# Moving the K and Q stack loads to the ScalarE queue, a fourth score bank in the last step, and a reworked softmax row sum for the last half

A Trainium2 kernel in raw Bass, reviewed for correctness before it was run.

## The reference

~~~python
import numpy as np
import jax
import jax.numpy as jnp
def _softmax(x, axis=-1):
    return jax.nn.softmax(x, axis=axis)
def _gelu(x):
    return jax.nn.gelu(x, approximate=True)
def _silu(x):
    return jax.nn.silu(x)
def _sigmoid(x):
    return jax.nn.sigmoid(x)
def _layernorm(x, axis=-1, eps=1e-05):
    m = jnp.mean(x, axis=axis, keepdims=True)
    v = jnp.var(x, axis=axis, keepdims=True)
    return (x - m) / jnp.sqrt(v + eps)
def _scatter_add(tgt, idx, src, axis=0):
    return tgt.at[idx].add(src)
def _segment_sum(src, seg, n):
    return jax.ops.segment_sum(src, seg, n)
kernel_name = 'mk_adaln_ffn_d1_seqx_r2_d1fd78'
def setup_inputs(seed: int=0):
    np.random.seed(seed)
    _w = jnp.asarray
    def _rec_inputs():
        import jax
        import jax.numpy as jnp
        _rk = jax.random.key(seed)
        x = 7.22e-05 + 1 * jax.random.normal(jax.random.fold_in(_rk, 1), (8, 512, 1024), jnp.float32)
        _lenS = 512 - jax.random.randint(jax.random.fold_in(_rk, 7), (8,), 0, max(1, 512 // 4) + 1, jnp.int32)
        _lenS2 = 512 - jax.random.randint(jax.random.fold_in(_rk, 8), (8,), 0, max(1, 512 // 4) + 1, jnp.int32)
        cond_2048 = jax.random.bernoulli(jax.random.fold_in(_rk, 11), 0.8975, (8, 1024)).astype(jnp.float32)
        return (x, cond_2048)
    x, cond_2048 = _rec_inputs()
    def _L0_cond_setup():
        import jax, jax.numpy as jnp
        import numpy as np
        import math
        D_MODEL = 512
        NUM_HEAD = 16
        NEG_INF = -1e+30
        key = jax.random.key(seed)
        k_x, k_m, k_q, k_k, k_v = jax.random.split(key, 5)
        B, C, T = (4, D_MODEL, 1024)
        x = jax.random.normal(k_x, (B, C, T), dtype=jnp.float32)
        mask = (jax.random.uniform(k_m, (B, T)) < 0.9).astype(jnp.float32)
        limit = math.sqrt(6.0 / (C + C))
        Wq = jax.random.uniform(k_q, (C, C), minval=-limit, maxval=limit, dtype=jnp.float32)
        Wk = jax.random.uniform(k_k, (C, C), minval=-limit, maxval=limit, dtype=jnp.float32)
        Wv = jax.random.uniform(k_v, (C, C), minval=-limit, maxval=limit, dtype=jnp.float32)
        b = jnp.zeros((1,), dtype=jnp.float32)
        return {'x': x, 'mask': mask, 'Wq': Wq, 'Wk': Wk, 'Wv': Wv, 'b': b}
    _L0_cond_all = _L0_cond_setup()
    _L0_cond_in = {k: v for k, v in _L0_cond_all.items() if k in ('Wq', 'Wk', 'Wv', 'b')}
    del _L0_cond_all
    def _L0_ffn_setup():
        import jax, jax.numpy as jnp
        import numpy as np
        EPS = 1e-07
        def per_token_quant_int8(x, eps=EPS):
            absmax = jnp.max(jnp.abs(x), axis=-1, keepdims=True)
            scale = jnp.maximum(absmax, eps) / 127.0
            q = jnp.clip(jnp.round(x / scale), -128, 127).astype(jnp.int8)
            return (q, scale)
        key = jax.random.key(seed)
        k1, k2, k3, k4 = jax.random.split(key, 4)
        B, S, IN, OUT = (4, 2048, 1024, 1024)
        x = jax.random.normal(k1, (B, S, IN), dtype=jnp.float32)
        weight = jax.random.randint(k2, (OUT, IN), -127, 128, dtype=jnp.int32).astype(jnp.int8)
        w_scale = jax.random.uniform(k3, (OUT, 1), dtype=jnp.float32) * 0.01 + 0.0001
        bias = jax.random.normal(k4, (OUT,), dtype=jnp.float32)
        return {'x': x, 'weight': weight, 'w_scale': w_scale, 'bias': bias}
    _L0_ffn_all = _L0_ffn_setup()
    _L0_ffn_in = {k: v for k, v in _L0_ffn_all.items() if k in ('weight', 'w_scale', 'bias')}
    del _L0_ffn_all
    return {'x': x, 'cond_2048': cond_2048, 'L0_cond_Wq': _L0_cond_in['Wq'], 'L0_cond_Wk': _L0_cond_in['Wk'], 'L0_cond_Wv': _L0_cond_in['Wv'], 'L0_cond_b': _L0_cond_in['b'], 'L0_ffn_weight': _L0_ffn_in['weight'], 'L0_ffn_w_scale': _L0_ffn_in['w_scale'], 'L0_ffn_bias': _L0_ffn_in['bias']}
def reference(x, cond_2048, L0_cond_Wq, L0_cond_Wk, L0_cond_Wv, L0_cond_b, L0_ffn_weight, L0_ffn_w_scale, L0_ffn_bias):
    import jax
    import jax.numpy as jnp
    def _L0_cond_ref(x, mask, Wq, Wk, Wv, b):
        import jax, jax.numpy as jnp
        import numpy as np
        import math
        D_MODEL = 512
        NUM_HEAD = 16
        NEG_INF = -1e+30
        B, C, T = x.shape
        H = NUM_HEAD
        Dh = C // H
        def proj(W):
            y = jnp.einsum('oc,bct->bto', W, x)
            return y.reshape(B, T, H, Dh).transpose(0, 2, 1, 3)
        Q, K, V = (proj(Wq), proj(Wk), proj(Wv))
        att = jnp.einsum('bhqd,bhkd->bhqk', Q, K) * (1.0 / math.sqrt(Dh))
        att = att + b[0]
        m = mask[:, None, None, :]
        att = att * m + (1.0 - m) * NEG_INF
        att = jax.nn.softmax(att, axis=-1)
        y = jnp.einsum('bhqk,bhkd->bhqd', att, V)
        y = y.transpose(0, 2, 1, 3).reshape(B, T, C)
        return y.transpose(0, 2, 1)
    def _L0_ffn_ref(x, weight, w_scale, bias):
        import jax, jax.numpy as jnp
        import numpy as np
        EPS = 1e-07
        def per_token_quant_int8(x, eps=EPS):
            absmax = jnp.max(jnp.abs(x), axis=-1, keepdims=True)
            scale = jnp.maximum(absmax, eps) / 127.0
            q = jnp.clip(jnp.round(x / scale), -128, 127).astype(jnp.int8)
            return (q, scale)
        q, in_scale = per_token_quant_int8(x)
        acc = jnp.einsum('bsk,nk->bsn', q, weight, preferred_element_type=jnp.int32)
        out = acc.astype(jnp.float32) * in_scale * w_scale[:, 0] + bias
        return out.astype(jnp.float16)
    x = x + _L0_ffn_ref(_L0_cond_ref(x, cond_2048, L0_cond_Wq, L0_cond_Wk, L0_cond_Wv, L0_cond_b), L0_ffn_weight, L0_ffn_w_scale, L0_ffn_bias)
    return x
_drawn_inputs = setup_inputs
def setup_inputs(seed=0):
    import zlib
    import numpy as np
    out = dict(_drawn_inputs(seed))
    spreads = {}
    factors = {}
    for name, (base, spread) in spreads.items():
        noise = np.random.default_rng([zlib.crc32(name.encode()), seed]).standard_normal(out[name].shape)
        drawn = base * np.exp(spread * noise) if base else spread * noise
        out[name] = jnp.asarray(drawn.astype(out[name].dtype))
    for name, factor in factors.items():
        out[name] = (out[name] * factor).astype(out[name].dtype)
    return out
~~~

## The kernel before

This version passed the check below.

Parts that the change does not touch are left out, as marked.

~~~python
from contextlib import ExitStack
import concourse.bass as bass
from concourse import mybir
ALU = mybir.AluOpType
ACT = mybir.ActivationFunctionType
AX_X = mybir.AxisListType.X
F32 = mybir.dt.float32
F32R = mybir.dt.float32r
BF16 = mybir.dt.bfloat16
F16 = mybir.dt.float16
I8 = mybir.dt.int8
I32 = mybir.dt.int32
P = 128
B, C, T = 8, 512, 1024
H, DH = 16, 32
GH = P // DH
G = H // GH
STEPS = B * G
CT = C // P
TT = T // P
N = 512
QH = T // N
NEG = -1e30
LIFT = 2.0 ** 33
EPS = 1e-07
MAGIC = 1.5 * 2.0 ** 23
ROW_BIAS = 3 * DH
ROW_MAX = ROW_BIAS + 2
ROWS = ROW_MAX + 2
UNITS = QH * TT * GH
PAIRS = GH * TT
CHUNK = PAIRS // 2
LOADS_K, LOADS_Q = 16 * 5, 16 * 3
RING = 8
PAIRS_OF_TILES = ((0, 1), (2, 3), (6, 5))
FIRST, ADDED = 4, (1, 3, 7, 5)
ADDS = len(ADDED)
FREED = {FIRST: 1, **{tile: k + 1 for k, tile in enumerate(ADDED)}}
READ_BY = {a: i for i, (a, b) in enumerate(PAIRS_OF_TILES)}
SUMMED_BY = {b: i for i, (a, b) in enumerate(PAIRS_OF_TILES)}
LAST = STEPS - 1
LAST_ADDS = TT - 3
LAST_ADD_UNITS = [40, 44, 48, 51, 57]
OWN = 20
EARLY = (UNITS - OWN) // 2
SUMS_1, TURN_Q, FFN, SUMS_0 = 23, 47, 51, 55
EXTRAS = (SUMS_1, TURN_Q, FFN, SUMS_0)
USES = [use for t in range(1, UNITS, 2) for use in ((("max", t), ("extra", t)) if t in EXTRAS else (("max", t),))]
PLACE = {use: i for i, use in enumerate(USES)}
SCORES = 3
MAX_ROWS = 16
GROUPS = 3 * TT
STAGES = 2 * CT
PROJECTED = GROUPS * B
def wait(eng, sem, value):
    if not isinstance(value, int) or value > 0:
        eng.wait_ge(sem, value)
def score_bank(t):
    return (t - (t > SUMS_1)) % SCORES
def score_before(t):
    if t == SUMS_1 + 1:
        return t - 1
    return t - 4 if SUMS_1 + 1 < t < SUMS_1 + 1 + SCORES else t - SCORES
def max_of_slot(s, t):
    return (s + 1, (t - OWN) // 2) if t >= OWN else (s, (t + UNITS - OWN) // 2)
def has_max(t, ahead):
    return ahead or t < OWN
def load_q(eng, qk_d, q_stack, s, par, half, k, loaded):
    part = (0, 0, 1)[k]
    rows = qk_d[part][bass.ds(s * P, P), half * N:(half + 1) * N].rearrange("(h r) t -> r h t", h=GH)
    eng.dma_start(q_stack[par][k * DH:(k + 1) * DH, half, :, :].bitcast(F32), rows).then_inc(loaded[par], 16)
def load_k(eng, qk_d, k_stack, s, par, k, loaded):
    part = (2, 3, 2)[k]
    rows = qk_d[part][bass.ds(s * P, P), :].rearrange("(h r) t -> r h t", h=GH)
    eng.dma_start(k_stack[par][k * DH:(k + 1) * DH, :, :].bitcast(F32), rows).then_inc(loaded[par], 16)
def load_bias(eng, bias_d, k_stack, s, par, part, loaded):
    row = bias_d[part][bass.ds(s, 1), :].rearrange("o (h t) -> o h t", h=1).to_broadcast([1, GH, T])
    eng.dma_start(k_stack[par][ROW_BIAS + part:ROW_BIAS + part + 1, :, :].bitcast(F32), row).then_inc(loaded[par], 16)
def set_rows(nc, q_stack, k_stack, stack_set):
    nc.gpsimd.memset(k_stack[ROW_BIAS:ROWS, :, :].bitcast(F32), 1.0).then_inc(stack_set, 1)
    nc.gpsimd.memset(q_stack[ROW_BIAS:ROWS, :, :, :].bitcast(F32), LIFT).then_inc(stack_set, 1)
def row_max(pe, ring, q_stack, k_stack, par, pair, half, rowmax_done):
    chunk, h, qt = pair // CHUNK, pair // GH % GH, pair % GH
    mm = pe.matmul(ring[:, half * N:(half + 1) * N], q_stack[par][0:ROW_MAX, chunk, h, qt * P:(qt + 1) * P],
                   k_stack[par][0:ROW_MAX, h, half * N:(half + 1) * N], start=True, stop=True)
    if half == 1:
        mm.then_inc(rowmax_done, 1)
def reduce_max(nc, dve, ring, neg_max, s, pair, rowmax_done, neg_max_done, doubled):
    dve.wait_ge(rowmax_done, PAIRS * s + pair + 1)
    nc.vector.tensor_reduce(neg_max[:, pair // CHUNK, pair % CHUNK:pair % CHUNK + 1], ring[:, :],
                            AX_X, ALU.max, negate=True).then_inc(neg_max_done, 1)
    if pair % CHUNK == CHUNK - 1:
        dve.wait_ge(neg_max_done, PAIRS * s + pair + 1)
        nc.vector.tensor_copy(neg_max[:, pair // CHUNK, CHUNK:2 * CHUNK], neg_max[:, pair // CHUNK, 0:CHUNK]).then_inc(doubled, 1)
def turn_max(pe, buf, neg_max, ident, s, chunk, doubled, maxT_done):
    pe.wait_ge(doubled, 2 * s + chunk + 1)
    pe.transpose(buf[0:2 * CHUNK, 0:P], neg_max[:, chunk, :], ident[:, :]).then_inc(maxT_done, 1)
def high_max(nc, act, buf, max_parts, marks, s, chunk, maxT_done, max_rows, max_hi_done):
    act.wait_ge(maxT_done, 2 * s + chunk + 1)
    wait(act, max_rows[chunk], MAX_ROWS * s)
    nc.scalar.activation(max_parts[:, chunk, :], buf[0:2 * CHUNK, 0:P], ACT.Identity, scale=marks[:, 1:2]).then_inc(max_hi_done, 1)
def low_max(nc, dve, buf, max_parts, marks, s, chunk, max_hi_done, max_lo_done):
    dve.wait_ge(max_hi_done, 2 * s + chunk + 1)
    nc.vector.scalar_tensor_tensor(max_parts[:, chunk, :], buf[0:2 * CHUNK, 0:P], marks[:, 0:1],
                                   max_parts[:, chunk, :].bitcast(F32), ALU.mult, ALU.subtract).then_inc(max_lo_done, 1)
def store_max(sp, q_stack, max_parts, par, chunk, max_rows):
    dst = q_stack[par][ROW_MAX:ROW_MAX + 2, chunk, :, :]
    sp.dma_start(dst.bitcast(F32), max_parts[:, chunk, :].bitcast(F32)).then_inc(max_rows[chunk], 16)
def project(nc, x, mask, wqT, wkT, wvT, qk_d, v_d, bias_d, cond_b, fw, wT, ws_rep, fb_rep, w_scale, f_bias,
            banks, ring, q_stack, k_stack, neg_max, max_parts, marks, ident, v_out, v_stored,
# ... lines 111 to 113 left out
    QHI, QLO, KHI, KLO = range(4)
    with ExitStack() as ctx:
        sb = lambda name, shape, dt: ctx.enter_context(nc.sbuf_tensor(name, shape, dt))
        sem = lambda name: sems.enter_context(nc.semaphore(name))
# ... lines 118 to 159 left out
        V_BANKS = tuple((bank + SCORES - TT) % SCORES for bank in range(SCORES))
        TURN_BANK = banks[7]
        TURN_AFTER = CHUNK + 2
        TURN_STORE = TURN_AFTER * 4 // (3 * CT)
# ... lines 164 to 457 left out
def attend(nc, x, qk_d, v_d, bias_d, fw, ws_rep, fb_rep, out,
# ... lines 459 to 462 left out
    with ExitStack() as ctx:
        sb = lambda name, shape, dt: ctx.enter_context(nc.sbuf_tensor(name, shape, dt))
        sem = lambda name: sems.enter_context(nc.semaphore(name))
# ... lines 466 to 475 left out
        floor = sb("floor", [P, 1], F32)
        scale = sb("scale", [P, 1], F32)
        inv_scale = sb("inv_scale", [P, 1], F32)
        prod = sb("prod", [P, 2, N], F32)
        half16 = sb("half16", [P, 2, N], F16)
        ident16 = sb("ident16", [P, P], BF16)
        ones = sb("ones", [P, DH], F32)
        magic = sb("magic", [P, 2], F32)
        score = banks[0:SCORES]
        pv = banks[7]
        res = v_out[:, :, :].rearrange("p a c -> p (a c)")
        const_set = sem("const_set")
        ident16_set = sem("ident16_set")
        zeroed = sem("zeroed")
        res_loaded = sem("res_loaded")
        out_stored = sem("out_stored")
        score_done = sem("score_done")
        pv_done = sem("pv_done")
        sum_done = sem("sum_done")
# ... lines 495 to 505 left out
        scale_done = sem("scale_done")
        inv_done = sem("inv_done")
        rounded = sem("rounded")
        q_done = sem("q_done")
        prod_done = sem("prod_done")
        acc_done = sem("acc_done")
        pair_begun = sem("pair_begun")
        pair_done = [sem(f"pair_done{i}") for i in range(len(PAIRS_OF_TILES))]
        half_done = sem("half_done")
        last_added = sem("last_added")
        last_rounded = sem("last_rounded")
        last_q_done = sem("last_q_done")
        last_half_done = sem("last_half_done")
        last_res_done = sem("last_res_done")
        res_done = sem("res_done")
        def halves_before(s, half):
            return QH * s + half
        def ring_of(par, use):
            return ring[(len(USES) * par + PLACE[use]) % 2]
# ... lines 525 to 537 left out
        def _(sp):
            def store_out(s, half):
                sp.wait_ge(res_done, 2 * s + half + 1)
                sp.dma_start(out[bass.ds(s * P, P), half * N:(half + 1) * N],
                             res[:, half * N:(half + 1) * N]).then_inc(out_stored, 16)
            def step(s, par, prev=True, ahead=True):
                first = isinstance(s, int) and s == 0
                if ahead and not first:
                    sp.wait_ge(score_done, UNITS * s)
                    for k in range(3):
                        load_k(sp, qk_d, k_stack, s + 1, 1 - par, k, k_loaded)
                    for part in range(2):
                        load_bias(sp, bias_d, k_stack, s + 1, 1 - par, part, k_loaded)
                if not isinstance(s, int) or s >= 2:
                    store_out(s - 2, 1)
                if ahead:
                    if first:
                        for i in range(2):
                            sp.wait_ge(v_stored[i], 16 * B * TT // 2)
                    wait(sp, pv_done, QH * TT * s)
                    sp.dma_start(v_in[:, 1 - par, :, :], v_d[bass.ds(s + 1, 1)].rearrange("o p a c -> (o p) a c")).then_inc(v_loaded[1 - par], 16)
                sp.wait_ge(max_lo_done, 2 * s + 2)
                store_max(sp, q_stack, max_parts, par, 1, max_rows)
                sp.wait_ge(score_done, UNITS * s + UNITS // 2)
                if ahead:
                    for k in range(3):
                        load_q(sp, qk_d, q_stack, s + 1, 1 - par, 1, k, q2_loaded)
                if ahead and not (isinstance(s, int) and s + 2 >= STEPS):
                    for k in range(3):
                        load_q(sp, qk_d, q_stack, s + 2, par, 0, k, q1_loaded)
                if prev:
                    wait(sp, out_stored, 32 * (s - 1))
                    sp.dma_start(res[:, :], x[bass.ds((s - 1) * P, P), :]).then_inc(res_loaded, 16)
                if ahead:
                    sp.wait_ge(max_lo_done, 2 * s + 3)
                    store_max(sp, q_stack, max_parts, 1 - par, 0, max_rows)
                if prev:
                    store_out(s - 1, 0)
            sp.wait_ge(proj_done, PROJECTED)
# ... lines 577 to 584 left out
            store_out(LAST - 1, 1)
            sp.wait_ge(out_stored, 32 * LAST)
            sp.dma_start(res[:, :], x[LAST * P:STEPS * P, :]).then_inc(res_loaded, 16)
            store_out(LAST, 0)
            sp.wait_ge(last_res_done, 1)
            sp.dma_start(out[LAST * P:STEPS * P, N:2 * N], res[:, N:2 * N]).then_inc(out_stored, 16)
            sp.wait_ge(out_stored, 32 * STEPS)
        @block.tensor
        def _(pe):
# ... lines 594 to 600 left out
            def wait_ring(s, use):
                kind, t = use
                if kind == "max":
                    own, pair = max_of_slot(s, t)
                    pe.wait_ge(neg_max_done, PAIRS * own + pair + 1)
                elif t in (SUMS_1, SUMS_0):
                    wait(pe, sums_out, 2 * s + (t == SUMS_0))
                    if not isinstance(s, int) or s + (t == SUMS_0) < STEPS:
                        pe.wait_ge(max_lo_done, 2 * s + (2 if t == SUMS_1 else 3))
                elif t == TURN_Q:
                    pe.wait_ge(qT_out, s)
                else:
                    pe.wait_ge(prod_done, 2 * s)
            def take_ring(s, par, use):
                if isinstance(s, int) and (s < 0 or s == 0 and PLACE[use] < 2):
                    pe.wait_ge(neg_max_done, EARLY)
                else:
                    back, i = s, PLACE[use] - 2
                    while True:
# ... lines 620 to 623 left out
                        i -= 2
                    wait_ring(back, USES[i])
                return ring_of(par, use)
            def scores(s, par, t):
                half, kt, h = t // (TT * GH), t // GH % TT, t % GH
                if isinstance(s, int) and s == 0 and t < SCORES:
                    pe.wait_ge(v_done, B * TT - SCORES + 1 + t)
                if t % (UNITS // 2) == 0:
                    pe.wait_ge(max_rows[half], MAX_ROWS * (s + 1))
                wait(pe, exp_done, UNITS * s + score_before(t) + 1)
                pe.matmul(score[score_bank(t)][:, :], k_stack[par][0:ROWS, h, kt * P:(kt + 1) * P],
                          q_stack[par][0:ROWS, half, h, :], start=True, stop=True).then_inc(score_done, 1)
            def next_max(s, par, t):
                own, pair = max_of_slot(s, t)
                stack = 1 - par if t >= OWN else par
                if t % 2 == 0:
                    if isinstance(own, int) and (own, pair) == (1, 0):
                        pe.wait_ge(stack_set, 4)
                    if pair == 0:
                        pe.wait_ge(k_loaded[stack], LOADS_K * uses(own, stack))
                        pe.wait_ge(q1_loaded[stack], LOADS_Q * uses(own, stack))
                    if pair == CHUNK:
                        pe.wait_ge(q2_loaded[stack], LOADS_Q * uses(own, stack))
                    buf = take_ring(s, par, ("max", t + 1))
                else:
                    buf = ring_of(par, ("max", t))
                row_max(pe, buf, q_stack, k_stack, stack, pair, t % 2, rowmax_done)
            def weigh(s, par, kt):
                half = kt // TT
                pe.wait_ge(exp_done, UNITS * s + GH * (kt + 1))
                if kt == 0:
                    pe.wait_ge(v_loaded[par], 16 * uses(s, par))
                if kt % TT == 0:
                    wait(pe, y_raw_done, 2 * s + half)
                for h in range(GH):
                    mm = pe.matmul(pv[h * DH:(h + 1) * DH, :], v_in[:, par, kt % TT, h * DH:(h + 1) * DH],
                                   probs[:, kt % RING, h, :], start=(kt % TT == 0), stop=(kt % TT == TT - 1))
                mm.then_inc(pv_done, 1)
            def sum_rows(s, half, buf):
                if isinstance(s, int) and (s, half) == (0, 0):
                    pe.wait_ge(const_set, 3)
                pe.wait_ge(acc_done, ADDS * halves_before(s, half) + ADDS)
                for h in range(GH):
                    mm = pe.matmul(buf[h * DH:(h + 1) * DH, 0:N], ones[:, :], acc[:, half, h, :], start=True, stop=True)
                mm.then_inc(sum_done, 1)
            def sum_last(buf):
                pe.wait_ge(last_added, LAST_ADDS)
                for h in range(GH):
                    pe.matmul(buf[h * DH:(h + 1) * DH, 0:N], ones[:, :], acc[:, 1, h, :], start=True, stop=False)
                for h in range(GH):
                    pe.matmul(buf[h * DH:(h + 1) * DH, 0:N], ones[:, :], probs[:, TT - 2, h, :], start=False, stop=False)
                weigh(LAST, LAST % 2, QH * TT - 1)
                for h in range(GH):
                    mm = pe.matmul(buf[h * DH:(h + 1) * DH, 0:N], ones[:, :], probs[:, TT - 1, h, :], start=False, stop=True)
                mm.then_inc(sum_done, 1)
            def turn_q(s, buf):
                if isinstance(s, int) and s == 0:
                    pe.wait_ge(ident16_set, 1)
                    pe.wait_ge(fw_done, 1)
                pe.wait_ge(q_done, s + 1)
                if isinstance(s, int) and s == LAST:
                    pe.wait_ge(last_q_done, 1)
                buf16 = buf[:, :].bitcast(BF16)
                for tt in range(TT):
                    tr = pe.transpose(buf16[:, tt * P:(tt + 1) * P], q_int[:, tt * P:(tt + 1) * P], ident16[:, :])
                tr.then_inc(qT_done, 1)
            def ffn(s, buf):
                pe.wait_ge(qT_out, s + 1)
                for half in range(2):
                    cols = slice(half * N, (half + 1) * N)
                    for tt in range(TT):
                        mm = pe.matmul(buf[:, cols], qT[:, tt, :], fw[:, tt, cols], start=(tt == 0), stop=(tt == TT - 1))
                    mm.then_inc(ffn_done, 1)
            def step(s, par, prev=True, ahead=True):
                for t in range(UNITS):
                    scores(s, par, t)
                    if has_max(t, ahead):
                        next_max(s, par, t)
                    if t == GH - 1 and prev:
                        weigh(s - 1, 1 - par, QH * TT - 1)
                    if t % GH == (GH - 1 if ahead or t < OWN else GH - 2) and t > GH:
                        weigh(s, par, t // GH - 1)
                    use = ("extra", t)
                    if t == SUMS_1:
                        buf = take_ring(s, par, use)
                        turn_max(pe, buf[:, N:2 * N], neg_max, ident, s, 1, doubled, maxT_done)
                        if prev:
                            sum_rows(s - 1, 1, buf)
                    if t == SUMS_0:
                        buf = take_ring(s, par, use)
                        if ahead:
                            turn_max(pe, buf[:, N:2 * N], neg_max, ident, s + 1, 0, doubled, maxT_done)
                        sum_rows(s, 0, buf)
                    if t == TURN_Q and prev:
                        turn_q(s - 1, take_ring(s, par, use))
                    if t == FFN and prev:
                        ffn(s - 1, take_ring(s, par, use))
            all_steps(pe, step)
            sum_last(take_ring(STEPS, STEPS % 2, ("extra", SUMS_1)))
            turn_q(LAST, take_ring(STEPS, STEPS % 2, ("extra", TURN_Q)))
            ffn(LAST, take_ring(STEPS, STEPS % 2, ("extra", FFN)))
        @block.scalar
        def _(act):
            def exps(s, t):
                half, kt, h = t // (TT * GH), t // GH % TT, t % GH
                if h == 0:
                    wait(act, pv_done, QH * TT * s + t // GH - RING + 1)
                    before = halves_before(s, half) - 1
                    if kt in FREED:
                        wait(act, acc_done, ADDS * before + FREED[kt])
                    elif kt in READ_BY:
                        wait(act, pair_done[READ_BY[kt]], 16 * (before + 1))
                    else:
                        wait(act, sum_done, before + 1)
                act.wait_ge(score_done, UNITS * s + t + 1)
                nc.scalar.activation(probs[:, kt, h, :], score[score_bank(t)][:, :], ACT.Exp).then_inc(exp_done, 1)
            def take_y(s, half):
                act.wait_ge(pv_done, QH * TT * s + (half + 1) * TT)
                wait(act, y_done, 2 * (s - 1) + half + 1)
                nc.scalar.activation(y_raw[:, half, :], pv[:, :], ACT.Copy).then_inc(y_raw_done, 1)
            def round_rows(s, cols=slice(0, T)):
                if s == 0:
                    act.wait_ge(const_set, 3)
                act.wait_ge(inv_done, s + 1)
                nc.scalar.activation(y[:, cols], y[:, cols], ACT.Identity, bias=magic[:, 0:1], scale=inv_scale[:, 0:1]).then_inc(rounded, 1)
            def make_ints(s, cols=slice(0, T)):
                act.wait_ge(rounded, s + 1)
                wait(act, qT_done, s)
                nc.scalar.activation(q_int[:, cols], y[:, cols], ACT.Identity, bias=magic[:, 1:2]).then_inc(q_done, 1)
            def step(s, par, prev=True, ahead=True):
                for t in range(UNITS):
                    exps(s, t)
                    if t == 3 and prev:
                        take_y(s - 1, 1)
                    if t == SUMS_1:
                        high_max(nc, act, ring_of(par, ("extra", SUMS_1))[:, N:2 * N], max_parts, marks, s, 1, maxT_done, max_rows, max_hi_done)
                    if t == 35:
                        take_y(s, 0)
                    if t == 39 and prev:
                        round_rows(s - 1)
                    if t == 43 and prev:
                        make_ints(s - 1)
# ... lines 766 to 774 left out
        def _(dve):
            dve.wait_ge(proj_done, PROJECTED)
            for i in range(2):
                dve.wait_ge(part_stored[i], 16 * B * STAGES)
            nc.vector.memset(ones[:, :], 1.0).then_inc(const_set, 1)
            nc.vector.memset(magic[:, 0:1], MAGIC).then_inc(const_set, 1)
            nc.vector.memset(magic[:, 1:2], -MAGIC).then_inc(const_set, 1)
            def recip(s, half, buf):
                dve.wait_ge(sum_done, 2 * s + half + 1)
                wait(dve, recip_done, 2 * s + half)
                nc.vector.transpose(sums_turned[:, :, :].rearrange("p b c -> p (b c)"), buf[:, 0:N]).then_inc(sums_out, 1)
                dve.wait_ge(sums_out, 2 * s + half + 1)
                wait(dve, factor_done, 2 * s + half)
                nc.vector.reciprocal(recips[:, :], sums_turned[:, :, 0]).then_inc(recip_done, 1)
            def spread(s, half):
                dve.wait_ge(recip_done, 2 * s + half + 1)
                wait(dve, y_done, 2 * (s - 1) + half + 1)
                nc.vector.transpose(factor[:, half, :].rearrange("p (b c) -> p b c", c=DH),
                                    recips[:, :].rearrange("p (b o) -> p b o", o=1).to_broadcast([P, N // DH, DH])).then_inc(factor_done, 1)
            def take_absmax(s, half):
                dve.wait_ge(y_done, 2 * s + half + 1)
                nc.vector.tensor_reduce(absmax[:, half:half + 1], y[:, half * N:(half + 1) * N], AX_X, ALU.max,
                                        apply_absolute_value=True).then_inc(absmax_done, 1)
            def take_floor(s):
                dve.wait_ge(absmax_done, 2 * s + 1)
                nc.vector.tensor_scalar(floor[:, :], absmax[:, 0:1], EPS, None, ALU.max).then_inc(floor_done, 1)
            def scales(s):
                dve.wait_ge(absmax_done, 2 * s + 2)
                dve.wait_ge(floor_done, s + 1)
                wait(dve, prod_done, 2 * s)
                nc.vector.tensor_scalar(scale[:, :], absmax[:, 1:2], floor[:, 0:1], 1.0 / 127.0, ALU.max, ALU.mult).then_inc(scale_done, 1)
                dve.wait_ge(scale_done, s + 1)
                nc.vector.reciprocal(inv_scale[:, :], scale[:, :]).then_inc(inv_done, 1)
            def add_last(k):
                dve.wait_ge(exp_done, UNITS * LAST + GH * (TT + k + 1))
                if k == 1:
                    dve.wait_ge(sum_done, 2 * LAST)
                    first = probs[:, 0, :, :]
                else:
                    dve.wait_ge(last_added, k - 1)
                    first = acc[:, 1, :, :]
                nc.vector.tensor_tensor(acc[:, 1, :, :], first, probs[:, k, :, :], ALU.add).then_inc(last_added, 1)
            def normalise_last():
                dve.wait_ge(factor_done, 2 * STEPS)
                dve.wait_ge(pv_done, QH * TT * STEPS)
                dve.wait_ge(q_done, LAST)
                nc.vector.tensor_tensor(y[:, N:2 * N], pv[:, :], factor[:, 1, :], ALU.mult).then_inc(y_done, 1)
            def round_last():
                dve.wait_ge(inv_done, STEPS)
                nc.vector.tensor_scalar(y[:, N:2 * N], y[:, N:2 * N], inv_scale[:, 0:1], MAGIC, ALU.mult, ALU.add).then_inc(last_rounded, 1)
                dve.wait_ge(last_rounded, 1)
                dve.wait_ge(qT_done, LAST)
                nc.vector.tensor_scalar(q_int[:, N:2 * N], y[:, N:2 * N], -MAGIC, None, ALU.add).then_inc(last_q_done, 1)
            def finish_last():
                dve.wait_ge(prod_done, 2 * STEPS)
                nc.vector.tensor_tensor(half16[:, 1, :], prod[:, 1, :], fb_rep[:, N:2 * N], ALU.add).then_inc(last_half_done, 1)
                dve.wait_ge(last_half_done, 1)
                dve.wait_ge(res_loaded, 16 * STEPS)
                nc.vector.tensor_tensor(res[:, N:2 * N], res[:, N:2 * N], half16[:, 1, :], ALU.add).then_inc(last_res_done, 1)
            def take_qT(s, buf):
                dve.wait_ge(qT_done, s + 1)
                wait(dve, ffn_done, 2 * s)
                nc.vector.tensor_copy(qT[:, :, :].rearrange("p a b -> p (a b)"), buf[:, :].bitcast(BF16)[:, 0:T]).then_inc(qT_out, 1)
            def scale_product(s, half, buf):
                dve.wait_ge(ffn_done, 2 * s + half + 1)
                wait(dve, half_done, 2 * (s - 1) + half + 1)
                nc.vector.scalar_tensor_tensor(prod[:, half, :], buf[:, half * N:(half + 1) * N], scale[:, 0:1],
                                               ws_rep[:, half * N:(half + 1) * N], ALU.mult, ALU.mult).then_inc(prod_done, 1)
            def step(s, par, prev=True, ahead=True):
                for t in range(UNITS):
# ... lines 845 to 849 left out
                    if t == SUMS_1 and prev:
                        recip(s - 1, 1, ring_of(par, ("extra", SUMS_1)))
                    if t == SUMS_1 + 4 and prev:
                        spread(s - 1, 1)
                        take_absmax(s - 1, 0)
                        take_floor(s - 1)
                    if t == 35 and prev:
                        take_absmax(s - 1, 1)
                        scales(s - 1)
                    if not ahead and t in LAST_ADD_UNITS:
                        add_last(LAST_ADD_UNITS.index(t) + 1)
                    if t == TURN_Q and prev:
                        take_qT(s - 1, ring_of(par, ("extra", TURN_Q)))
                    if t == FFN and prev:
                        for half in range(2):
                            scale_product(s - 1, half, ring_of(par, ("extra", FFN)))
                    if t == SUMS_0 and ahead:
                        low_max(nc, dve, ring_of(par, ("extra", SUMS_0))[:, N:2 * N], max_parts, marks, s + 1, 0, max_hi_done, max_lo_done)
                    if t == SUMS_0:
                        recip(s, 0, ring_of(par, ("extra", SUMS_0)))
# ... lines 870 to 885 left out
        def _(pool):
# ... lines 887 to 893 left out
            nc.gpsimd.affine_select(out=ident16[:, :], in_=ident16[:, :], compare_op=ALU.not_equal, fill=1.0, base=0,
                                    pattern=[[-1, P]], channel_multiplier=1).then_inc(ident16_set, 1)
            def begin_pair(s, half, i):
                a, b = PAIRS_OF_TILES[i]
                pool.wait_ge(pv_done, QH * TT * s + half * TT + b + 1)
                if a > b:
                    pool.wait_ge(exp_done, UNITS * s + GH * (half * TT + a + 1))
                pool.sem_inc(pair_begun, 1)
                pool.dma_start(probs[:, b, :, :], probs[:, a, :, :], accum_op=ALU.add).then_inc(pair_done[i], 16)
            def add(s, half, k):
                tile = ADDED[k]
                if tile in SUMMED_BY:
                    pool.wait_ge(pair_done[SUMMED_BY[tile]], 16 * (halves_before(s, half) + 1))
                if k == 0:
                    pool.wait_ge(exp_done, UNITS * s + GH * (half * TT + FIRST + 1))
                    wait(pool, sum_done, halves_before(s, half) - 1)
                    first = probs[:, FIRST, :, :]
                else:
                    if tile not in SUMMED_BY:
                        pool.wait_ge(exp_done, UNITS * s + GH * (half * TT + tile + 1))
                    pool.wait_ge(acc_done, ADDS * halves_before(s, half) + k)
                    first = acc[:, half, :, :]
                nc.gpsimd.tensor_tensor(acc[:, half, :, :], first, probs[:, tile, :, :], ALU.add).then_inc(acc_done, 1)
            def normalise(s, half):
                pool.wait_ge(factor_done, 2 * s + half + 1)
                pool.wait_ge(y_raw_done, 2 * s + half + 1)
                if half == 0:
                    wait(pool, q_done, s)
                nc.gpsimd.tensor_tensor(y[:, half * N:(half + 1) * N], y_raw[:, half, :], factor[:, half, :],
                                        ALU.mult).then_inc(y_done, 1)
            def finish(s, half):
                cols = slice(half * N, (half + 1) * N)
                pool.wait_ge(prod_done, 2 * s + half + 1)
                nc.gpsimd.tensor_tensor(half16[:, half, :], prod[:, half, :], fb_rep[:, cols], ALU.add).then_inc(half_done, 1)
                pool.wait_ge(half_done, 2 * s + half + 1)
                pool.wait_ge(res_loaded, 16 * (s + 1))
                nc.gpsimd.tensor_tensor(res[:, cols], res[:, cols], half16[:, half, :], ALU.add).then_inc(res_done, 1)
            def step(s, par, prev=True, ahead=True):
                if prev:
# ... lines 933 to 936 left out
                if prev:
                    normalise(s - 1, 0)
                begin_pair(s, 0, 1)
                add(s, 0, 0)
                if prev:
                    normalise(s - 1, 1)
                begin_pair(s, 0, 2)
                for k in range(1, 4):
                    add(s, 0, k)
                if ahead:
                    begin_pair(s, 1, 0)
                    begin_pair(s, 1, 1)
                    add(s, 1, 0)
                if prev:
                    finish(s - 1, 0)
                if ahead:
                    begin_pair(s, 1, 2)
                if prev:
                    finish(s - 1, 1)
# ... lines 956 to 961 left out
def program(nc, x, mask, wqT, wkT, wvT, cond_b, wT, w_scale, f_bias, out):
    x = x.rearrange("b c t -> (b c) t")
    out = out.rearrange("b c t -> (b c) t")
    qk_d = [nc.dram_tensor(f"qk_part{i}", [B * C, T], F32, kind="Internal").ap() for i in range(4)]
    v_d = nc.dram_tensor("v_steps", [STEPS, P, TT, P], F32, kind="Internal").ap()
    bias_d = [nc.dram_tensor(f"bias_part{i}", [STEPS, T], F32, kind="Internal").ap() for i in range(2)]
    with ExitStack() as ctx:
        fw = ctx.enter_context(nc.sbuf_tensor("fw", [P, TT, T], BF16))
        ws_rep = ctx.enter_context(nc.sbuf_tensor("ws_rep", [P, T], F32))
        fb_rep = ctx.enter_context(nc.sbuf_tensor("fb_rep", [P, T], F32))
        q_stack = [ctx.enter_context(nc.sbuf_tensor(f"q_stack{i}", [P, QH, GH, N], F32R)) for i in range(2)]
        k_stack = [ctx.enter_context(nc.sbuf_tensor(f"k_stack{i}", [P, GH, T], F32R)) for i in range(2)]
        neg_max = ctx.enter_context(nc.sbuf_tensor("neg_max", [P, 2, 2 * CHUNK], F32))
        max_parts = ctx.enter_context(nc.sbuf_tensor("max_parts", [2 * CHUNK, 2, P], F32R))
        marks = ctx.enter_context(nc.sbuf_tensor("marks", [2 * CHUNK, 2], F32))
        ident = ctx.enter_context(nc.sbuf_tensor("ident", [P, P], F32))
        v_out = ctx.enter_context(nc.sbuf_tensor("v_out", [P, 2, C], F32))
        v_in = ctx.enter_context(nc.sbuf_tensor("v_in", [P, 2, TT, P], F32))
        score = [ctx.enter_context(nc.psum_tensor(f"score{i}", [P, N], F32)) for i in range(SCORES)]
        ring = [ctx.enter_context(nc.psum_tensor(f"ring{i}", [P, 2 * N], F32)) for i in range(2)]
        pv = ctx.enter_context(nc.psum_tensor("pv", [P, N], F32))
        banks = score + [buf[:, half * N:(half + 1) * N] for buf in ring for half in range(2)] + [pv]
        stack_set, rowmax_done, neg_max_done, ident_set, doubled, maxT_done, max_hi_done, max_lo_done, proj_done, v_done, fw_done = (
            ctx.enter_context(nc.semaphore(name)) for name in
            ("stack_set", "rowmax_done", "neg_max_done", "ident_set", "doubled", "maxT_done", "max_hi_done", "max_lo_done",
             "proj_done", "v_done", "fw_done"))
        k_loaded, q1_loaded, q2_loaded, max_rows, v_stored, v_loaded, part_stored = (
            [ctx.enter_context(nc.semaphore(f"{name}{i}")) for i in range(2)]
# ... lines 990 to 998 left out
def kernel(x, cond_2048, L0_cond_Wq, L0_cond_Wk, L0_cond_Wv, L0_cond_b, L0_ffn_weight, L0_ffn_w_scale, L0_ffn_bias):
# ... lines 1000 to 1010 left out
    for name, a in laid_out.items():
        a = np.ascontiguousarray(a)
        arrays[name] = a
        aps.append(nc.dram_tensor(name, a.shape, mybir.dt.from_np(a.dtype), kind="ExternalInput").ap())
    aps.append(nc.dram_tensor("out", (B, C, T), F32, kind="ExternalOutput").ap())
# ... lines 1016 to 1019 left out
~~~

## The change

The change takes the per-step K and Q loads off the SP queue and issues them from ScalarE at fixed units, so that SP is left with bias, V, max-row, residual and output traffic. In the last step the ring's second half is no longer needed for row maxima, so it joins the score rotation as a fourth bank. The last half's row sum no longer runs as a chain of VectorE adds. Two DMA pair additions fold tiles 0 and 2 into tiles 1 and 3, and TensorE accumulates the remaining tiles through the ones matrix, starting before the step ends.

~~~diff
--- before.py
+++ after.py
@@ -38,30 +38,31 @@
 FREED = {FIRST: 1, **{tile: k + 1 for k, tile in enumerate(ADDED)}}
 READ_BY = {a: i for i, (a, b) in enumerate(PAIRS_OF_TILES)}
 SUMMED_BY = {b: i for i, (a, b) in enumerate(PAIRS_OF_TILES)}
 LAST = STEPS - 1
-LAST_ADDS = TT - 3
-LAST_ADD_UNITS = [40, 44, 48, 51, 57]
 OWN = 20
 EARLY = (UNITS - OWN) // 2
 SUMS_1, TURN_Q, FFN, SUMS_0 = 23, 47, 51, 55
 EXTRAS = (SUMS_1, TURN_Q, FFN, SUMS_0)
 USES = [use for t in range(1, UNITS, 2) for use in ((("max", t), ("extra", t)) if t in EXTRAS else (("max", t),))]
 PLACE = {use: i for i, use in enumerate(USES)}
 SCORES = 3
+LOAD_K, LOAD_Q1, LOAD_Q0 = (0, 3, 7), (32, 36, 40), (44, 48, 52)
 MAX_ROWS = 16
 GROUPS = 3 * TT
 STAGES = 2 * CT
 PROJECTED = GROUPS * B
 def wait(eng, sem, value):
     if not isinstance(value, int) or value > 0:
         eng.wait_ge(sem, value)
-def score_bank(t):
+def score_bank(s, t):
+    if isinstance(s, int) and s == LAST and t > SUMS_1:
+        return (t - SUMS_1 - 1 + SCORES) % (SCORES + 1)
     return (t - (t > SUMS_1)) % SCORES
-def score_before(t):
-    if t == SUMS_1 + 1:
-        return t - 1
-    return t - 4 if SUMS_1 + 1 < t < SUMS_1 + 1 + SCORES else t - SCORES
+def score_before(s, t):
+    earlier = [(i - UNITS, score_bank(None, i)) for i in range(UNITS)] + [(i, score_bank(s, i)) for i in range(t)]
+    used = [i for i, bank in earlier if bank == score_bank(s, t)]
+    return used[-1] if used else None
 def max_of_slot(s, t):
     return (s + 1, (t - OWN) // 2) if t >= OWN else (s, (t + UNITS - OWN) // 2)
 def has_max(t, ahead):
     return ahead or t < OWN
@@ -481,8 +482,10 @@
         ident16 = sb("ident16", [P, P], BF16)
         ones = sb("ones", [P, DH], F32)
         magic = sb("magic", [P, 2], F32)
         score = banks[0:SCORES]
+        last_use = (len(USES) * (LAST % 2) + PLACE["extra", SUMS_0]) % 2
+        score = score + [ring[last_use][:, N:2 * N]]
         pv = banks[7]
         res = v_out[:, :, :].rearrange("p a c -> p (a c)")
         const_set = sem("const_set")
         ident16_set = sem("ident16_set")
@@ -511,9 +514,8 @@
         acc_done = sem("acc_done")
         pair_begun = sem("pair_begun")
         pair_done = [sem(f"pair_done{i}") for i in range(len(PAIRS_OF_TILES))]
         half_done = sem("half_done")
-        last_added = sem("last_added")
         last_rounded = sem("last_rounded")
         last_q_done = sem("last_q_done")
         last_half_done = sem("last_half_done")
         last_res_done = sem("last_res_done")
@@ -543,29 +545,20 @@
             def step(s, par, prev=True, ahead=True):
                 first = isinstance(s, int) and s == 0
                 if ahead and not first:
                     sp.wait_ge(score_done, UNITS * s)
-                    for k in range(3):
-                        load_k(sp, qk_d, k_stack, s + 1, 1 - par, k, k_loaded)
                     for part in range(2):
                         load_bias(sp, bias_d, k_stack, s + 1, 1 - par, part, k_loaded)
                 if not isinstance(s, int) or s >= 2:
                     store_out(s - 2, 1)
+                sp.wait_ge(max_lo_done, 2 * s + 2)
+                store_max(sp, q_stack, max_parts, par, 1, max_rows)
+                sp.wait_ge(score_done, UNITS * s + UNITS // 2)
                 if ahead:
                     if first:
                         for i in range(2):
                             sp.wait_ge(v_stored[i], 16 * B * TT // 2)
-                    wait(sp, pv_done, QH * TT * s)
                     sp.dma_start(v_in[:, 1 - par, :, :], v_d[bass.ds(s + 1, 1)].rearrange("o p a c -> (o p) a c")).then_inc(v_loaded[1 - par], 16)
-                sp.wait_ge(max_lo_done, 2 * s + 2)
-                store_max(sp, q_stack, max_parts, par, 1, max_rows)
-                sp.wait_ge(score_done, UNITS * s + UNITS // 2)
-                if ahead:
-                    for k in range(3):
-                        load_q(sp, qk_d, q_stack, s + 1, 1 - par, 1, k, q2_loaded)
-                if ahead and not (isinstance(s, int) and s + 2 >= STEPS):
-                    for k in range(3):
-                        load_q(sp, qk_d, q_stack, s + 2, par, 0, k, q1_loaded)
                 if prev:
                     wait(sp, out_stored, 32 * (s - 1))
                     sp.dma_start(res[:, :], x[bass.ds((s - 1) * P, P), :]).then_inc(res_loaded, 16)
                 if ahead:
@@ -629,10 +622,13 @@
                 if isinstance(s, int) and s == 0 and t < SCORES:
                     pe.wait_ge(v_done, B * TT - SCORES + 1 + t)
                 if t % (UNITS // 2) == 0:
                     pe.wait_ge(max_rows[half], MAX_ROWS * (s + 1))
-                wait(pe, exp_done, UNITS * s + score_before(t) + 1)
-                pe.matmul(score[score_bank(t)][:, :], k_stack[par][0:ROWS, h, kt * P:(kt + 1) * P],
+                if score_before(s, t) is None:
+                    pe.wait_ge(neg_max_done, PAIRS * STEPS)
+                else:
+                    wait(pe, exp_done, UNITS * s + score_before(s, t) + 1)
+                pe.matmul(score[score_bank(s, t)][:, :], k_stack[par][0:ROWS, h, kt * P:(kt + 1) * P],
                           q_stack[par][0:ROWS, half, h, :], start=True, stop=True).then_inc(score_done, 1)
             def next_max(s, par, t):
                 own, pair = max_of_slot(s, t)
                 stack = 1 - par if t >= OWN else par
@@ -665,18 +661,17 @@
                 pe.wait_ge(acc_done, ADDS * halves_before(s, half) + ADDS)
                 for h in range(GH):
                     mm = pe.matmul(buf[h * DH:(h + 1) * DH, 0:N], ones[:, :], acc[:, half, h, :], start=True, stop=True)
                 mm.then_inc(sum_done, 1)
-            def sum_last(buf):
-                pe.wait_ge(last_added, LAST_ADDS)
+            def sum_tile(tile, buf, start=False, stop=False):
+                if tile in SUMMED_BY:
+                    pe.wait_ge(pair_done[SUMMED_BY[tile]], 16 * QH * STEPS)
+                else:
+                    pe.wait_ge(exp_done, UNITS * LAST + GH * (TT + tile + 1))
                 for h in range(GH):
-                    pe.matmul(buf[h * DH:(h + 1) * DH, 0:N], ones[:, :], acc[:, 1, h, :], start=True, stop=False)
-                for h in range(GH):
-                    pe.matmul(buf[h * DH:(h + 1) * DH, 0:N], ones[:, :], probs[:, TT - 2, h, :], start=False, stop=False)
-                weigh(LAST, LAST % 2, QH * TT - 1)
-                for h in range(GH):
-                    mm = pe.matmul(buf[h * DH:(h + 1) * DH, 0:N], ones[:, :], probs[:, TT - 1, h, :], start=False, stop=True)
-                mm.then_inc(sum_done, 1)
+                    mm = pe.matmul(buf[h * DH:(h + 1) * DH, 0:N], ones[:, :], probs[:, tile, h, :], start=start, stop=stop)
+                if stop:
+                    mm.then_inc(sum_done, 1)
             def turn_q(s, buf):
                 if isinstance(s, int) and s == 0:
                     pe.wait_ge(ident16_set, 1)
                     pe.wait_ge(fw_done, 1)
@@ -700,9 +695,9 @@
                     if has_max(t, ahead):
                         next_max(s, par, t)
                     if t == GH - 1 and prev:
                         weigh(s - 1, 1 - par, QH * TT - 1)
-                    if t % GH == (GH - 1 if ahead or t < OWN else GH - 2) and t > GH:
+                    if t % GH == GH - 1 and t > GH:
                         weigh(s, par, t // GH - 1)
                     use = ("extra", t)
                     if t == SUMS_1:
                         buf = take_ring(s, par, use)
@@ -717,10 +712,19 @@
                     if t == TURN_Q and prev:
                         turn_q(s - 1, take_ring(s, par, use))
                     if t == FFN and prev:
                         ffn(s - 1, take_ring(s, par, use))
+                    if not ahead and t == UNITS - GH - 1:
+                        last_sums = take_ring(STEPS, STEPS % 2, ("extra", SUMS_1))
+                        sum_tile(4, last_sums, start=True)
+                        sum_tile(1, last_sums)
+                    if not ahead and t == UNITS - 1:
+                        sum_tile(5, last_sums)
+                        sum_tile(6, last_sums)
+                        weigh(s, par, QH * TT - 1)
+                        sum_tile(7, last_sums)
+                        sum_tile(3, last_sums, stop=True)
             all_steps(pe, step)
-            sum_last(take_ring(STEPS, STEPS % 2, ("extra", SUMS_1)))
             turn_q(LAST, take_ring(STEPS, STEPS % 2, ("extra", TURN_Q)))
             ffn(LAST, take_ring(STEPS, STEPS % 2, ("extra", FFN)))
         @block.scalar
         def _(act):
@@ -735,9 +739,9 @@
                         wait(act, pair_done[READ_BY[kt]], 16 * (before + 1))
                     else:
                         wait(act, sum_done, before + 1)
                 act.wait_ge(score_done, UNITS * s + t + 1)
-                nc.scalar.activation(probs[:, kt, h, :], score[score_bank(t)][:, :], ACT.Exp).then_inc(exp_done, 1)
+                nc.scalar.activation(probs[:, kt, h, :], score[score_bank(s, t)][:, :], ACT.Exp).then_inc(exp_done, 1)
             def take_y(s, half):
                 act.wait_ge(pv_done, QH * TT * s + (half + 1) * TT)
                 wait(act, y_done, 2 * (s - 1) + half + 1)
                 nc.scalar.activation(y_raw[:, half, :], pv[:, :], ACT.Copy).then_inc(y_raw_done, 1)
@@ -749,11 +753,22 @@
             def make_ints(s, cols=slice(0, T)):
                 act.wait_ge(rounded, s + 1)
                 wait(act, qT_done, s)
                 nc.scalar.activation(q_int[:, cols], y[:, cols], ACT.Identity, bias=magic[:, 1:2]).then_inc(q_done, 1)
+            def loads(s, par, t, ahead):
+                if s > 0 and ahead and t in LOAD_K:
+                    if t == LOAD_K[0]:
+                        act.wait_ge(score_done, UNITS * s)
+                    load_k(act, qk_d, k_stack, s + 1, 1 - par, LOAD_K.index(t), k_loaded)
+                if ahead and t in LOAD_Q1:
+                    load_q(act, qk_d, q_stack, s + 1, 1 - par, 1, LOAD_Q1.index(t), q2_loaded)
+                if t in LOAD_Q0 and s + 2 < STEPS:
+                    act.wait_ge(score_done, UNITS * s + UNITS // 2)
+                    load_q(act, qk_d, q_stack, s + 2, par, 0, LOAD_Q0.index(t), q1_loaded)
             def step(s, par, prev=True, ahead=True):
                 for t in range(UNITS):
                     exps(s, t)
+                    loads(s, par, t, ahead)
                     if t == 3 and prev:
                         take_y(s - 1, 1)
                     if t == SUMS_1:
                         high_max(nc, act, ring_of(par, ("extra", SUMS_1))[:, N:2 * N], max_parts, marks, s, 1, maxT_done, max_rows, max_hi_done)
@@ -804,17 +819,8 @@
                 wait(dve, prod_done, 2 * s)
                 nc.vector.tensor_scalar(scale[:, :], absmax[:, 1:2], floor[:, 0:1], 1.0 / 127.0, ALU.max, ALU.mult).then_inc(scale_done, 1)
                 dve.wait_ge(scale_done, s + 1)
                 nc.vector.reciprocal(inv_scale[:, :], scale[:, :]).then_inc(inv_done, 1)
-            def add_last(k):
-                dve.wait_ge(exp_done, UNITS * LAST + GH * (TT + k + 1))
-                if k == 1:
-                    dve.wait_ge(sum_done, 2 * LAST)
-                    first = probs[:, 0, :, :]
-                else:
-                    dve.wait_ge(last_added, k - 1)
-                    first = acc[:, 1, :, :]
-                nc.vector.tensor_tensor(acc[:, 1, :, :], first, probs[:, k, :, :], ALU.add).then_inc(last_added, 1)
             def normalise_last():
                 dve.wait_ge(factor_done, 2 * STEPS)
                 dve.wait_ge(pv_done, QH * TT * STEPS)
                 dve.wait_ge(q_done, LAST)
@@ -855,10 +861,8 @@
                         take_floor(s - 1)
                     if t == 35 and prev:
                         take_absmax(s - 1, 1)
                         scales(s - 1)
-                    if not ahead and t in LAST_ADD_UNITS:
-                        add_last(LAST_ADD_UNITS.index(t) + 1)
                     if t == TURN_Q and prev:
                         take_qT(s - 1, ring_of(par, ("extra", TURN_Q)))
                     if t == FFN and prev:
                         for half in range(2):
@@ -942,8 +946,10 @@
                     normalise(s - 1, 1)
                 begin_pair(s, 0, 2)
                 for k in range(1, 4):
                     add(s, 0, k)
+                    if not ahead and k > 1:
+                        begin_pair(s, 1, k - 2)
                 if ahead:
                     begin_pair(s, 1, 0)
                     begin_pair(s, 1, 1)
                     add(s, 1, 0)
~~~

## The check

The check is the build for the chip, then a run in the instruction-level simulator with its race detector on. The run must end, and the outputs must be finite and agree with the reference within bounds. The ways it can end:

A. it passes
B. a data race: two accesses to the same memory (SBUF, PSUM or DRAM) that nothing orders, a PSUM bank conflict among them
C. a semaphore race: a wait that different increments can meet, or an increment or clear that is not ordered with a wait and can change what the wait sees
D. deadlock or hang: instructions wait on each other for ever, whether the build finds the cycle, the simulator stops, or the run times out
E. NaN or inf turns up in an output or on the way
F. wrong values: finite, but they differ from the reference by more than the check allows
G. a read of memory that was never written or still holds another tile's data, or an access out of bounds
H. the build refuses the kernel: no space, an operand or instruction that the hardware rules do not allow, or a check of the builder such as low-precision accumulation
I. the chip stops the program with an error

## The review, before the run

**Last-half row sum (least trusted).** `sum_tile` picks its wait by `if tile in SUMMED_BY`. From `PAIRS_OF_TILES = ((0, 1), (2, 3), (6, 5))`, `SUMMED_BY` is {1: 0, 3: 1, 5: 2}. The calls are tiles 4, 1, 5, 6, 7, 3. Tiles 5 and 6 are passed separately, so the plan leaves pair (6, 5) unsummed. Yet tile 5 is in `SUMMED_BY`, so `sum_tile(5, last_sums)` waits for `pair_done[2]` at `16 * QH * STEPS` = 1024.

Increments of `pair_done[2]`:
- `begin_pair(s, 0, 2)` runs in all 32 steps.
- `begin_pair(s, 1, 2)` stands under `if ahead`, so it runs in 31 steps.
- The new loop calls `begin_pair(s, 1, k - 2)` for k = 2 and 3, which gives pairs 0 and 1 only.

The total is 63 × 16 = 1008. The omitted Pool tail cannot hold the missing call. In the old version, which passed, `add_last` summed tile 5 and TensorE summed tile 6 separately, so a folded pair would have counted tile 6 twice.

TensorE therefore stops at t = 63 of step 31. `weigh(s, par, QH * TT - 1)`, the stop matmul and its `sum_done` never come. VectorE's last `recip`, the last `turn_q` and `ffn`, and SP's final stores all hang behind it.

Tiles 1 and 3 do reach 64 × 16 = 1024. Tiles 4, 6 and 7 take the `exp_done` branch and are met.

**Pool order in the last step.** `begin_pair(s, 1, 0)` waits for `pv_done` 16s+10, which is the weigh at t = 43. `add(s, 0, 3)` follows it. ScalarE needs that add only at kt = 5 (t = 52), and TensorE only at t = 55. Pair 1 needs the weigh at t = 51. There is no cycle here.

**Fourth score bank.** `PLACE["extra", SUMS_0]` is 31, so the bank is `ring[1][:, N:2N]`. Its last row-max user is t = 19, pair 31 of step 31. `pe.wait_ge(neg_max_done, PAIRS * STEPS)` covers that read. Later uses of `ring[1]` are `turn_q` (1024 bf16 columns, the first bank only) and `sum_rows` (`0:N`). The `turn_max` in the second bank is skipped without `ahead`. Safe.

**`score_before`.** Ordinary steps give t−1 at 24, t−4 at 25 and 26 and otherwise t−3, as before. In the last step, t = 25, 26, 27 wait on 21, 22, 23, and t = 28 waits on 24. Safe.

**K loads.** `exps(s, 0)` waits past `UNITS * s`, so the readers from step s−1 are done. Three ScalarE loads plus two SP bias loads still make 80 per use. The next use is ordered behind `score_done`. TensorE waits at t = 20, after the load at t = 7 has been issued.

**Q loads.** Half 1 loads at t = 32–40 follow all of step s−1, and TensorE needs them at t = 52. Half 0 loads wait for `UNITS * s + UNITS // 2`. The counts are unchanged.

**DRAM parts.** ScalarE has no visible `part_stored` wait. Its first load is at step 0, t = 32, and is ordered through VectorE's `part_stored` wait, `max_lo_done`, `max_rows[1]` and `score_done`.

**V load.** The `pv_done` wait is gone, but `score_done` at `UNITS * s + 32` follows the weigh at t = 3. `take_y` also links them through ScalarE. Safe.

**PSUM group.** The row sum stays open from t = 59 to 63 in `ring[0][:, 0:N]`. Each head has its own 32-partition quadrant, and nothing else starts a group there. The ring wait resolves to `prod_done` ≥ 62, which is met. As the Trainium skill's PSUM page says, groups in different quadrants of a bank are independent.

**Build.** `s > 0` in `loads` needs a Python integer on ScalarE. `round_rows` already tests a bare `s == 0`, which suggests that engine is unrolled.

Chances: A 4, B 3, C 1, D 87, E 0, F 2, G 0, H 3, I 0.

Forecast: D.

## The result

The version deadlocked.

~~~text
DeadlockException: Deadlock detected!
simulate(): machine quiescent with 42 timeline(s) still parked — deadlock:
  core 0 I-13361: parked on SemWait { wait: SyncWait { sync_type: semaphore, id: 176, ant_name: Some("inv_done"), wait_mode: sem_ge_imm, wait_value: Some(32), wait_reg: None }, receive_overhead_ns: 8 }
  core 0 I-13363: parked on DeviceAcquire { device: Engine { engine: Activation, component: WAIT_STAGE }, role: OTHER, parts: DeviceParts { mask: 65535, mode: 0 } }
  core 0 I-14359: parked on SemWait { wait: SyncWait { sync_type: semaphore, id: 163, ant_name: Some("sum_done"), wait_mode: sem_ge_imm, wait_value: Some(64), wait_reg: None }, receive_overhead_ns: 11 }
  core 0 I-15018: parked on SemWait { wait: SyncWait { sync_type: semaphore, id: 179, ant_name: Some("prod_done"), wait_mode: sem_ge_imm, wait_value: Some(63), wait_reg: None }, receive_overhead_ns: 35 }
  core 0 I-15020: parked on DeviceAcquire { device: Engine { engine: Pool, component: WAIT_STAGE }, role: OTHER, parts: DeviceParts { mask: 65535, mode: 0 } }
  core 0 I-4031: parked on SemWait { wait: SyncWait { sync_type: semaphore, id: 190, ant_name: Some("res_done"), wait_mode: sem_ge_imm, wait_value: Some(63), wait_reg: None }, receive_overhead_ns: 0 }
  core 0 I-7276: parked on DeviceAcquire { device: Engine { engine: PE, component: WAIT_STAGE }, role: OTHER, parts: DeviceParts { mask: 65535, mode: 0 } }
  core 0 I-7276: parked on SemWait { wait: SyncWait { sync_type: semaphore, id: 184, ant_name: Some("pair_done2"), wait_mode: sem_ge_imm, wait_value: Some(1024), wait_reg: None }, receive_overhead_ns: 29 }
  core 0 I-7277: parked on DeviceAcquire { device: Engine { engine: PE, component: WAIT_STAGE }, role: OTHER, parts: DeviceParts { mask: 65535, mode: 0 } }
  core 0 I-7278: parked on DeviceAcquire { device: Engine { engine: PE, component: WAIT_STAGE }, role: OTHER, parts: DeviceParts { mask: 65535, mode: 0 } }
  core 0 I-7279: parked on DeviceAcquire { device: Engine { engine: PE, component: WAIT_STAGE }, role: OTHER, parts: DeviceParts { mask: 65535, mode: 0 } }
  core 0 I-7281: parked on DeviceAcquire { device: Engine { engine: PE, component: WAIT_STAGE }, role: OTHER, parts: DeviceParts { mask: 65535, mode: 0 } }
  core 0 I-7282: parked on DeviceAcquire { device: Engine { engine: PE, component: WAIT_STAGE }, role: OTHER, parts: DeviceParts { mask: 65535, mode: 0 } }
  core 0 I-7283: parked on DeviceAcquire { device: Engine { engine: PE, component: WAIT_STAGE }, role: OTHER, parts: DeviceParts { mask: 65535, mode: 0 } }
[cut]
~~~

## The repair

A later version passed the same check. Against the failing version:

~~~diff
--- before.py
+++ after.py
@@ -33,18 +33,19 @@
 LOADS_K, LOADS_Q = 16 * 5, 16 * 3
 RING = 8
 PAIRS_OF_TILES = ((0, 1), (2, 3), (6, 5))
 FIRST, ADDED = 4, (1, 3, 7, 5)
 ADDS = len(ADDED)
 FREED = {FIRST: 1, **{tile: k + 1 for k, tile in enumerate(ADDED)}}
 READ_BY = {a: i for i, (a, b) in enumerate(PAIRS_OF_TILES)}
 SUMMED_BY = {b: i for i, (a, b) in enumerate(PAIRS_OF_TILES)}
 LAST = STEPS - 1
+LAST_PAIRED = {b: i for i, (a, b) in enumerate(PAIRS_OF_TILES[:2])}
 OWN = 20
 EARLY = (UNITS - OWN) // 2
 SUMS_1, TURN_Q, FFN, SUMS_0 = 23, 47, 51, 55
 EXTRAS = (SUMS_1, TURN_Q, FFN, SUMS_0)
 USES = [use for t in range(1, UNITS, 2) for use in ((("max", t), ("extra", t)) if t in EXTRAS else (("max", t),))]
 PLACE = {use: i for i, use in enumerate(USES)}
 SCORES = 3
 LOAD_K, LOAD_Q1, LOAD_Q0 = (0, 3, 7), (32, 36, 40), (44, 48, 52)
 MAX_ROWS = 16
@@ -657,20 +658,20 @@
                 mm.then_inc(pv_done, 1)
             def sum_rows(s, half, buf):
                 if isinstance(s, int) and (s, half) == (0, 0):
                     pe.wait_ge(const_set, 3)
                 pe.wait_ge(acc_done, ADDS * halves_before(s, half) + ADDS)
                 for h in range(GH):
                     mm = pe.matmul(buf[h * DH:(h + 1) * DH, 0:N], ones[:, :], acc[:, half, h, :], start=True, stop=True)
                 mm.then_inc(sum_done, 1)
             def sum_tile(tile, buf, start=False, stop=False):
-                if tile in SUMMED_BY:
-                    pe.wait_ge(pair_done[SUMMED_BY[tile]], 16 * QH * STEPS)
+                if tile in LAST_PAIRED:
+                    pe.wait_ge(pair_done[LAST_PAIRED[tile]], 16 * QH * STEPS)
                 else:
                     pe.wait_ge(exp_done, UNITS * LAST + GH * (TT + tile + 1))
                 for h in range(GH):
                     mm = pe.matmul(buf[h * DH:(h + 1) * DH, 0:N], ones[:, :], probs[:, tile, h, :], start=start, stop=stop)
                 if stop:
                     mm.then_inc(sum_done, 1)
             def turn_q(s, buf):
                 if isinstance(s, int) and s == 0:
                     pe.wait_ge(ident16_set, 1)
~~~

## Which parts matter

Each of these was run through the same check:

- only the part of the repair at lines 42 to 42 (from `OWN = 20`) of the failing version: deadlocked, as before

## Why

**The fault.** The last half's row sum waits on a semaphore value that the Pool program shown never produces. `sum_tile` chooses its wait by `if tile in SUMMED_BY`, and `SUMMED_BY` is built from all of `PAIRS_OF_TILES = ((0, 1), (2, 3), (6, 5))`. It is therefore {1: 0, 3: 1, 5: 2}. In the last half only the first two pairs are folded by DMA. Tiles 5 and 6 are summed one by one, as the separate calls `sum_tile(5, last_sums)` and `sum_tile(6, last_sums)` show.

**The count.** `begin_pair` adds 16 to `pair_done[i]`. For pair 2 the calls are:
- `begin_pair(s, 0, 2)` in each of the 32 steps;
- `begin_pair(s, 1, 2)` under `if ahead`, so in 31 steps;
- none from the new line `begin_pair(s, 1, k - 2)`, where k is 2 or 3, which names pairs 0 and 1.

That gives 63 × 16 = 1008. The wait asks for `16 * QH * STEPS` = 16 × 2 × 32 = 1024.

**Order in the code.** The waiter is the first `wait_ge` of `sum_tile(5, last_sums)`, in TensorE's last step at `t == UNITS - 1`. The holder would be one more `begin_pair` for pair 2 in Pool's last step. After the add loop of that step the printed code has only `finish` calls when `ahead` is false. So this is a missing increment, and no cycle is needed to explain it.

**The message.** I-7276 is parked on `pair_done2` with `wait_value: Some(1024)`, beside PE acquires. The other semaphore waits printed before the cut follow from it:
- `sum_done` at 64 is the last `recip`, `2 * s + half + 1` with s = 31 and half = 1. The missing stop matmul would raise it.
- `inv_done` at 32 fits `round_rows` of the last step, which needs the scale from the last half.
- `prod_done` at 63 is Pool's `finish` of the last step, which needs the last `ffn`.
- `res_done` at 63 is SP's `store_out(LAST, 0)`.

**The repair.** It adds `LAST_PAIRED`, built from `PAIRS_OF_TILES[:2]`, so {1: 0, 3: 1}. It then uses that map in both the test and the semaphore index of `sum_tile`. Tile 5 now takes the other branch and waits for `exp_done` at 64 × 31 + 4 × 14 = 2040, which ScalarE reaches with unit 55 of the last step. Tiles 1 and 3 keep their waits, and their pairs do reach 1024.

This cures the fault rather than silencing the check. The new wait names the real producer of tile 5, the exponentials. Tiles 4, 1 (holding 0 + 1), 5, 6, 7 and 3 (holding 2 + 3) cover all eight tiles once, and the repaired version passed the value check too.

The definition alone does nothing: with only that part the kernel deadlocked as before, since `sum_tile` still read `SUMMED_BY`. The two changed lines of `sum_tile` are what remove the wait. They need the definition, since the name would otherwise not exist (those lines alone: not run). The repair leaves the moved loads, the fourth score bank and the Pool loop as they were, so none of them had to change for the check to pass.

**Not settled.** The tool prints the wanted value of `pair_done2`, not the reached one; 1008 is counted from the code. Some Pool lines are left out, though the repair did not touch them. Issuing pair 2 in the last half as well would be another way to meet the wait, but `sum_tile(6, last_sums)` would then count tile 6 twice (not run).

## On a chip

A chip would hang as well: TensorE would wait for a semaphore value that no instruction brings about, and the run would end in an execution timeout. This rests on the code's counts and on the Trainium skill's page "Debugging Trainium Hangs", which lists unsatisfiable semaphore waits among the causes of kernel hangs.

## The review in hindsight

The review was right, and one step decided it. It expanded `SUMMED_BY` into {1: 0, 3: 1, 5: 2}, set that against the tile list 4, 1, 5, 6, 7, 3, and then counted `pair_done[2]` over all steps: 63 × 16 = 1008 against 1024. The tool's line for `pair_done2` with `wait_value: Some(1024)` is the wait it named.

It also dealt with the omitted Pool lines instead of assuming them empty. The earlier version summed tiles 5 and 6 separately in the last half, so a hidden call for pair 2 there would have counted tile 6 twice.

Its list of what would hang behind TensorE (the last `recip`, the last `turn_q` and `ffn`, SP's final stores) agrees with the parked waits on `sum_done`, `prod_done` and `res_done`. It did not list ScalarE's wait on `inv_done` or Pool's on `prod_done`, which does not affect the verdict.

## What to carry to other kernels

When a special last step uses only part of a scheme, check every table that was built for the whole scheme and is now looked up in that step. For each new wait with an absolute count, add up the increments over every step, half and guard such as `if ahead`, separately for each semaphore of a list. Here, by the count from the code, two of three semaphores reach 1024 and the third stops one DMA short. If the data has another producer in that step, the wait must be for that producer, or for something ordered after it.
